# Main stage, TensorE stream: filler matmuls during the first laps of the edge loop to hold the array clock up, with the loop split into a warm and a plain part

A Trainium2 kernel in raw Bass, reviewed for correctness before it was run.

## The reference

~~~python
import numpy as np
import jax
import jax.numpy as jnp
def _softmax(x, axis=-1):
    return jax.nn.softmax(x, axis=axis)
def _gelu(x):
    return jax.nn.gelu(x, approximate=True)
def _silu(x):
    return jax.nn.silu(x)
def _sigmoid(x):
    return jax.nn.sigmoid(x)
def _layernorm(x, axis=-1, eps=1e-05):
    m = jnp.mean(x, axis=axis, keepdims=True)
    v = jnp.var(x, axis=axis, keepdims=True)
    return (x - m) / jnp.sqrt(v + eps)
def _scatter_add(tgt, idx, src, axis=0):
    return tgt.at[idx].add(src)
def _segment_sum(src, seg, n):
    return jax.ops.segment_sum(src, seg, n)
kernel_name = 'mk_gnn_ffn_d1_gnn_r8_fcd58c'
def setup_inputs(seed: int=0):
    np.random.seed(seed)
    _w = jnp.asarray
    def _rec_inputs():
        import jax
        import jax.numpy as jnp
        _gk = jax.random.key(seed)
        x = 3.789e-05 + 1 * jax.random.normal(jax.random.fold_in(_gk, 1), (12500, 256), jnp.float32)
        src = jax.random.randint(jax.random.fold_in(_gk, 2), (200000,), 0, 12500, jnp.int32)
        dst = jnp.minimum((12500 * jax.random.uniform(jax.random.fold_in(_gk, 3), (200000,)) ** 2.0).astype(jnp.int32), 99999)
        _o = jnp.argsort(dst, stable=True)
        src = src[_o]
        dst = dst[_o]
        edge_attr3_1x1 = jax.random.uniform(jax.random.fold_in(_gk, 12), (200000, 1, 1), jnp.float32, 0.0, 0.999998)
        return (x, src, dst, edge_attr3_1x1)
    x, src, dst, edge_attr3_1x1 = _rec_inputs()
    def _L0_gnn_setup():
        import jax, jax.numpy as jnp
        import numpy as np
        N, F_IN, H, OUT, E = (4000, 256, 4, 64, 64000)
        NEG_SLOPE = 0.2
        key = jax.random.key(seed)
        ks = jax.random.split(key, 7)
        return {'feat': jax.random.normal(ks[0], (N, F_IN), dtype=jnp.float32), 'dist': jax.random.uniform(ks[1], (E, 1, 1), dtype=jnp.float32), 'W': jax.random.normal(ks[2], (F_IN, H * OUT), dtype=jnp.float32) * (1.0 / np.sqrt(F_IN)), 'w_att_src': jax.random.normal(ks[3], (1, H, OUT), dtype=jnp.float32) * 0.1, 'w_att_dst': jax.random.normal(ks[4], (1, H, OUT), dtype=jnp.float32) * 0.1, 'src': jax.random.randint(ks[5], (E,), 0, N, dtype=jnp.int32), 'dst': jax.random.randint(ks[6], (E,), 0, N, dtype=jnp.int32)}
    _L0_gnn_all = _L0_gnn_setup()
    _L0_gnn_in = {k: v for k, v in _L0_gnn_all.items() if k in ('W', 'w_att_src', 'w_att_dst')}
    del _L0_gnn_all
    def _L0_ffn_setup():
        import jax, jax.numpy as jnp
        import numpy as np
        E, D, H, TOP_K = (6, 256, 256, 2)
        ROUTER_H = D // 2
        key = jax.random.key(seed)
        ks = jax.random.split(key, 12)
        s = 1.0 / np.sqrt(D)
        sh = 1.0 / np.sqrt(H)
        sr = 1.0 / np.sqrt(ROUTER_H)
        return {'features': jax.random.normal(ks[0], (8, 512, D), dtype=jnp.float32), 'router_w1': jax.random.uniform(ks[1], (D, ROUTER_H), jnp.float32, -s, s), 'router_b1': jnp.zeros((ROUTER_H,), jnp.float32), 'router_w2': jax.random.uniform(ks[2], (ROUTER_H, E), jnp.float32, -sr, sr), 'router_b2': jnp.zeros((E,), jnp.float32), 'expert_w1': jax.random.uniform(ks[3], (E, D, H), jnp.float32, -s, s), 'expert_b1': jnp.zeros((E, H), jnp.float32), 'expert_w2': jax.random.uniform(ks[4], (E, H, H), jnp.float32, -sh, sh), 'expert_b2': jnp.zeros((E, H), jnp.float32), 'expert_w3': jax.random.uniform(ks[5], (E, H, D), jnp.float32, -sh, sh), 'expert_b3': jnp.zeros((E, D), jnp.float32)}
    _L0_ffn_all = _L0_ffn_setup()
    _L0_ffn_in = {k: v for k, v in _L0_ffn_all.items() if k in ('router_w1', 'router_b1', 'router_w2', 'router_b2', 'expert_w1', 'expert_b1', 'expert_w2', 'expert_b2', 'expert_w3', 'expert_b3')}
    del _L0_ffn_all
    return {'x': x, 'src': src, 'dst': dst, 'edge_attr3_1x1': edge_attr3_1x1, 'L0_gnn_W': _L0_gnn_in['W'], 'L0_gnn_w_att_src': _L0_gnn_in['w_att_src'], 'L0_gnn_w_att_dst': _L0_gnn_in['w_att_dst'], 'L0_ffn_router_w1': _L0_ffn_in['router_w1'], 'L0_ffn_router_b1': _L0_ffn_in['router_b1'], 'L0_ffn_router_w2': _L0_ffn_in['router_w2'], 'L0_ffn_router_b2': _L0_ffn_in['router_b2'], 'L0_ffn_expert_w1': _L0_ffn_in['expert_w1'], 'L0_ffn_expert_b1': _L0_ffn_in['expert_b1'], 'L0_ffn_expert_w2': _L0_ffn_in['expert_w2'], 'L0_ffn_expert_b2': _L0_ffn_in['expert_b2'], 'L0_ffn_expert_w3': _L0_ffn_in['expert_w3'], 'L0_ffn_expert_b3': _L0_ffn_in['expert_b3']}
def reference(x, src, dst, edge_attr3_1x1, L0_gnn_W, L0_gnn_w_att_src, L0_gnn_w_att_dst, L0_ffn_router_w1, L0_ffn_router_b1, L0_ffn_router_w2, L0_ffn_router_b2, L0_ffn_expert_w1, L0_ffn_expert_b1, L0_ffn_expert_w2, L0_ffn_expert_b2, L0_ffn_expert_w3, L0_ffn_expert_b3):
    import jax
    import jax.numpy as jnp
    def _L0_gnn_ref(feat, dist, W, w_att_src, w_att_dst, src, dst):
        import jax, jax.numpy as jnp
        import numpy as np
        N, F_IN, H, OUT, E = (4000, 256, 4, 64, 64000)
        NEG_SLOPE = 0.2
        n = feat.shape[0]
        ft = (feat @ W).reshape(n, H, OUT)
        e_src = jnp.sum(ft * w_att_src, axis=-1, keepdims=True)
        e_dst = jnp.sum(ft * w_att_dst, axis=-1, keepdims=True)
        e = e_src[src] + e_dst[dst]
        e = jnp.where(e >= 0, e, NEG_SLOPE * e)
        emax = jax.ops.segment_max(e, dst, num_segments=n)
        ex = jnp.exp(e - emax[dst])
        denom = jax.ops.segment_sum(ex, dst, num_segments=n)
        a = ex / denom[dst] * dist
        m = ft[src] * a
        out = jax.ops.segment_sum(m, dst, num_segments=n)
        return out.reshape(n, H * OUT)
    def _L0_ffn_ref(features, router_w1, router_b1, router_w2, router_b2, expert_w1, expert_b1, expert_w2, expert_b2, expert_w3, expert_b3):
        import jax, jax.numpy as jnp
        import numpy as np
        E, D, H, TOP_K = (6, 256, 256, 2)
        ROUTER_H = D // 2
        rh = jax.nn.relu(features @ router_w1 + router_b1)
        expert_logits = jax.nn.softmax(rh @ router_w2 + router_b2, axis=-1)
        top_w, top_i = jax.lax.top_k(expert_logits, TOP_K)
        routing_weights = jax.nn.softmax(top_w, axis=-1)
        h1 = jax.nn.relu(jnp.einsum('bsd,edh->bseh', features, expert_w1) + expert_b1)
        h2 = jax.nn.relu(jnp.einsum('bseh,ehf->bsef', h1, expert_w2) + expert_b2)
        expert_out = jnp.einsum('bsef,efo->bseo', h2, expert_w3) + expert_b3
        sel = jnp.take_along_axis(expert_out, top_i[:, :, :, None], axis=2)
        combined = jnp.sum(sel * routing_weights[..., None], axis=2)
        return combined
    x = x + _L0_gnn_ref(_layernorm(x, axis=-1), edge_attr3_1x1, L0_gnn_W, L0_gnn_w_att_src, L0_gnn_w_att_dst, src, dst)
    x = x + _L0_ffn_ref(_layernorm(x, axis=-1)[None], L0_ffn_router_w1, L0_ffn_router_b1, L0_ffn_router_w2, L0_ffn_router_b2, L0_ffn_expert_w1, L0_ffn_expert_b1, L0_ffn_expert_w2, L0_ffn_expert_b2, L0_ffn_expert_w3, L0_ffn_expert_b3)[0]
    return x
_drawn_inputs = setup_inputs
def setup_inputs(seed=0):
    import zlib
    import numpy as np
    out = dict(_drawn_inputs(seed))
    spreads = {'L0_ffn_router_b1': (0.0, 0.1),
     'L0_ffn_router_b2': (0.0, 0.1),
     'L0_ffn_expert_b1': (0.0, 0.691),
     'L0_ffn_expert_b2': (0.0, 0.293),
     'L0_ffn_expert_b3': (0.0, 0.1)}
    factors = {}
    for name, (base, spread) in spreads.items():
        noise = np.random.default_rng([zlib.crc32(name.encode()), seed]).standard_normal(out[name].shape)
        drawn = base * np.exp(spread * noise) if base else spread * noise
        out[name] = jnp.asarray(drawn.astype(out[name].dtype))
    for name, factor in factors.items():
        out[name] = (out[name] * factor).astype(out[name].dtype)
    return out
~~~

## The kernel before

This version passed the check below.

Parts that the change does not touch are left out, as marked.

~~~python
import numpy as np
import concourse.bass as bass
from concourse import mybir
from contextlib import ExitStack
F32 = mybir.dt.float32
BF16 = mybir.dt.bfloat16
I32 = mybir.dt.int32
ALU = mybir.AluOpType
ACT = mybir.ActivationFunctionType
AX = mybir.AxisListType
P = 128
N, D = 12500, 256
HEADS, OUT = 4, 64
E = 200000
GT = 8
GE = GT * P
NG = -(-E // GE)
EP = NG * GE
NB = -(-N // P)
NBD = NB + 1
LASTROWS = N - (NB - 1) * P
NPAIR = NB // 2
ROW = D + 2 * HEADS
MSG = D + HEADS
NF = D + 3 * HEADS
NX = 6
RH = 128
RING = 4
AHEAD = 3
NCH = NG // RING
CI = 6
NI = NG + NB - 1
HI = CI // 2
NSLOT = NCH * CI
NW = NSLOT + 4
SUMS_AT = 0
LOOK_AT = SUMS_AT + 4 * NW
NODE_AT = LOOK_AT + 2 * NW
READY = NODE_AT + 2 * NW
NIT = NSLOT // HI
TURNS = 7
DUE = READY + NIT + 2
REL = DUE + NIT + 1
PLAN = REL + NG
HB = 7
NQ = NB // HB
ER = 98
EW = EP // ER
PAD_DST = 99999.0
EPS = 1e-5
SLOPE = 0.2
SPREAD = 60.0
AR = 16
WAITING = 4
TINY = 1e-37
YW = D + 8
TILE = 2 * P
NT = NBD - 1 + NX - 1
BEYOND = 65536.0
RSQRT_BITS = float(0x5f3759df)
assert NIT % TURNS == 0 and NG % RING == 0 and NQ * HB == NB and NQ % 2 == 0 and NCH * CI >= NI and EW == 2 * GE and NB % 2 == 0
def identity(nc, ident, done, count):
    nc.gpsimd.memset(ident[:, :], 0.0).then_inc(done, 1)
    nc.gpsimd.wait_ge(done, count + 1)
    nc.gpsimd.affine_select(out=ident[:, :], in_=ident[:, :], compare_op=ALU.not_equal, fill=1.0,
                            base=0, pattern=[[-1, P]], channel_multiplier=1).then_inc(done, 1)
class Steps:
    def __init__(self, engine, sem, base=0):
        self.engine, self.sem, self.base, self.n = engine, sem, base, 0
    def did(self, instruction):
        instruction.then_inc(self.sem, 1)
        self.n += 1
    def settle(self):
        self.engine.wait_ge(self.sem, self.base + self.n)
def layer_norm_steps(nc, st, raw, stats, mv, rs, normed, n, free=None):
    dve = nc.vector
    v, r, t, half_bits = rs
    for i in range(n):
# ... lines 79 to 108 left out
class EdgeRows:
    def __init__(self, nc, ctx):
        self.raw = ctx.enter_context(nc.sbuf_tensor("edge_raw", [ER, 2, EW], I32))
        self.rows = ctx.enter_context(nc.sbuf_tensor("edge_rows", [ER, 3, EW], F32))
        self.falls = ctx.enter_context(nc.sbuf_tensor("edge_falls", [ER, EW], F32))
        self.next_i = ctx.enter_context(nc.sbuf_tensor("edge_next_i", [ER, 1], I32))
        self.nxt = ctx.enter_context(nc.sbuf_tensor("edge_next", [ER, 1], F32))
        self.some = ctx.enter_context(nc.sbuf_tensor("edge_some", [ER, 2], F32))
        self.ones = ctx.enter_context(nc.sbuf_tensor("edge_ones", [ER, 1], F32))
        names = ("padded", "loaded", "next_in", "made", "stored", "steps", "compared", "counted")
        self.padded, self.loaded, self.next_in, self.made, self.stored, self.steps, self.compared, self.counted = [
            ctx.enter_context(nc.semaphore("er_" + n)) for n in names]
    def pad(self, v):
# ... lines 122 to 124 left out
        v.memset(self.next_i[:, :], int(PAD_DST)).then_inc(self.padded, 1)
    def load(self, nc, sp, src, dst, dist):
        full = (ER - 1) * EW
        rest = E - full
# ... lines 129 to 138 left out
    def convert_and_compare(self, dve, v):
# ... lines 140 to 149 left out
        st.settle()
        st.did(v.tensor_reduce(self.some[:, 0:1], self.falls[:, 0:EW - 1], AX.X, ALU.max))
        st.did(v.tensor_tensor(self.some[:, 1:2], rows[:, 1, EW - 1:EW], self.nxt[:, :], ALU.is_gt))
        st.settle()
        v.nop().then_inc(self.compared, 1)
        self.compare_steps = st.n
    def keep_order(self, dve, v, ps, unsorted):
        st = Steps(dve, self.steps, self.compare_steps)
        dve.wait_ge(self.counted, 1)
        st.did(v.tensor_reduce(self.nxt[0:1, :], ps[0:1, 0:2], AX.X, ALU.max))
        st.settle()
        st.did(v.tensor_scalar(unsorted[:, :], self.nxt[0:1, :], 0.5, None, ALU.is_gt))
        st.settle()
def sort_edges(nc, K, edges, sorted_edges):
    NT = EP // P
    with ExitStack() as ctx:
        sb = lambda n, s, d=F32: ctx.enter_context(nc.sbuf_tensor("so_" + n, s, d))
        rows, wide = K.edge.rows, sb("wide", [ER, EW, 4])
        less, count = sb("less", [ER, EW]), sb("count", [ER, NBD])
        ones, earlier = sb("ones", [P, P]), sb("earlier", [P, P])
        cursor = sb("cursor", [1, NBD])
        edge, reached, own, place = sb("edge", [P, 4]), sb("reached", [P, NBD + 1]), sb("own", [P, NBD]), sb("place", [P, NBD])
        at, at_i = sb("at", [P, 1]), sb("at_i", [P, 1], I32)
        ps = [ctx.enter_context(nc.psum_tensor(f"so_ps{i}", [P, 512], F32)) for i in range(2)]
        names = ("made", "steps", "counted", "summed", "edge_in", "owned", "placed", "to_place",
                 "scattered", "read_back", "split", "stored")
        made, steps, counted, summed, edge_in, owned, placed, to_place, scattered, read_back, split, stored = [
            ctx.enter_context(nc.semaphore("so_" + n)) for n in names]
        block = ctx.enter_context(nc.Block("sort_edges"))
        @block.sync
        def _(sp):
            unsorted = sp.value_load(K.unsorted[0:1, 0:1], min_val=0, max_val=1)
            with sp.If(unsorted > 0):
                sp.wait_ge(counted, 1)
                with sp.Fori(0, NT) as t:
                    sp.wait_ge(placed, t + 1)
                    with nc.allow_non_contiguous_dma(reason="one edge to a partition"):
# ... lines 187 to 194 left out
        def _(pool):
            unsorted = pool.value_load(K.unsorted[0:1, 0:1], min_val=0, max_val=1)
            with pool.If(unsorted > 0):
# ... lines 198 to 201 left out
                pool.sem_inc(placed, 1)
                with pool.Fori(0, NT) as t:
                    pool.wait_ge(to_place, t + 1)
                    pool.sem_inc(made, 1)
# ... lines 206 to 210 left out
        def _(pe):
            unsorted = pe.value_load(K.unsorted[0:1, 0:1], min_val=0, max_val=1)
            with pe.If(unsorted > 0):
                pe.wait_ge(made, 2)
                pe.wait_ge(counted, 1)
                nc.tensor.matmul(ps[0][0:1, 0:NBD], ones[0:ER, 0:1], count[:, :], start=True, stop=True)\
                  .then_inc(summed, 1)
                with pe.Fori(0, NT) as t:
                    pe.wait_ge(owned, t + 1)
                    nc.tensor.matmul(ps[1][:, 0:NBD], earlier[:, :], own[:, :], start=True, stop=False)
                    nc.tensor.matmul(ps[1][:, 0:NBD], ones[0:1, :], cursor[:, :], start=False, stop=True)
                    nc.tensor.matmul(ps[0][0:1, 0:NBD], ones[:, 0:1], own[:, :], start=True, stop=True)\
                      .then_inc(summed, 1)
# ... lines 224 to 266 left out
def exact_bounds(nc, K, table, sched):
    BIG = 3e38
    with ExitStack() as ctx:
        sb = lambda n, s, d=F32: ctx.enter_context(nc.sbuf_tensor("xb_" + n, s, d))
# ... lines 271 to 274 left out
        ps = ctx.enter_context(nc.psum_tensor("xb_ps", [P, 512], F32))
        names = ("row_in", "idx_in", "idx_seen", "gathered", "steps", "spread", "masked_", "done")
        row_in, idx_in, idx_seen, gathered, steps, spread, maxed, done = [
            ctx.enter_context(nc.semaphore("xb_" + n)) for n in names]
# ... lines 279 to 325 left out
        def _(dve):
# ... lines 327 to 329 left out
            with dve.If(far > 0):
# ... lines 331 to 333 left out
                PER = 4 + 2 * GT
# ... lines 335 to 368 left out
def edge_tables(nc, edges, K, sched, table, w):
    with ExitStack() as ctx:
        sb = lambda n, s, d=F32: ctx.enter_context(nc.sbuf_tensor("et_" + n, s, d))
# ... lines 372 to 389 left out
        banks = [ctx.enter_context(nc.psum_tensor(f"et_T{i}", [P, 512], F32)) for i in range(2)]
        psT = [b[:, 0:4 * ER].rearrange("p (j q) -> p j q", j=4) for b in banks]
        psB = ctx.enter_context(nc.psum_tensor("et_B", [P, 512], F32))
        psC = ctx.enter_context(nc.psum_tensor("et_C", [P, 512], F32))
        psD = [ctx.enter_context(nc.psum_tensor(f"et_D{i}", [P, 512], F32)) for i in range(2)]
        marked = ctx.enter_context(nc.semaphore("et_marked"))
        names = ("consts", "turned", "copied", "steps", "asked", "summed", "stored")
        consts, turned, copied, steps, asked, summed, stored = [
            ctx.enter_context(nc.semaphore("et_" + n)) for n in names]
        block = ctx.enter_context(nc.Block("edge_tables"))
        @block.sync
        def _(sp):
            for i in range(RING):
                sp.dma_start(K.drow[:, i, :], edges[1, i * GE:(i + 1) * GE].partition_broadcast(P)).then_inc(K.spread_row[i], 16)
            rw1, rb1, rw2, rb2 = w[0:4]
            sp.dma_start(K.r1[:, :, :], rw1.rearrange("(c p) n -> p c n", p=P)).then_inc(K.weights_in, 16)
            sp.dma_start(K.r2[:, :], rw2).then_inc(K.weights_in, 16)
            sp.dma_start(K.rb[:, :], rb1.rearrange("(p a) -> p a", a=1)).then_inc(K.weights_in, 16)
# ... lines 408 to 419 left out
        def _(pe):
# ... lines 421 to 435 left out
            nc.tensor.matmul(psC[0:1, 0:320], ones[0:NB, :], item_cmp[0:NB, :],
                             start=True, stop=True).then_inc(summed, 1)
            for ps, column in ((psD[0], in_second), (psD[1], in_first)):
                x = nc.tensor.matmul(ps[0:1, 0:320], column[0:NB, :], item_eq[0:NB, :], start=True, stop=True)
            x.then_inc(marked, 1)
            pe.wait_ge(asked, 3)
            nc.tensor.matmul(psB[0:1, 0:NG], ones[0:NB, :], group_cmp[0:NB, :],
                             start=True, stop=True).then_inc(summed, 1)
            pe.wait_ge(asked, 4)
            nc.tensor.matmul(psC[0:NPAIR, 0:1], K.every_second[0:NB, :], first[0:NB, 1:2],
                             start=True, stop=True).then_inc(summed, 1)
            pe.wait_ge(asked, 5)
            nc.tensor.matmul(psB[0:1, 0:2 * NCH], ones[0:NPAIR, :], pair_cmp[:, :],
                             start=True, stop=True).then_inc(summed, 1)
        @block.vector
        def _(dve):
# ... lines 452 to 512 left out
            st.settle()
            def column(at, words, i, of):
                st.did(v.tensor_copy(tab[:, at + i:at + words * NW:words], of))
            st.did(v.memset(tab[:, SUMS_AT:SUMS_AT + 1], float(NB)))
# ... lines 517 to 532 left out
def lookup_table(nc, K, table):
    with ExitStack() as ctx:
        sb = lambda n, s, d=F32: ctx.enter_context(nc.sbuf_tensor("lt_" + n, s, d))
# ... lines 536 to 538 left out
        ps = ctx.enter_context(nc.psum_tensor("lt_ps", [P, 512], F32))
        psb = ctx.enter_context(nc.psum_tensor("lt_psb", [P, 512], F32))
        steps, asked, turned = [ctx.enter_context(nc.semaphore("lt_" + n)) for n in ("steps", "asked", "turned")]
# ... lines 542 to 546 left out
        def _(pe):
            pe.wait_ge(asked, 1)
            nc.tensor.transpose(ps[0:8, 0:P], ends[:, :], K.ident[:, :]).then_inc(turned, 1)
            pe.wait_ge(asked, 2)
            nc.tensor.matmul(psb[:, 0:8], endT[:, :].broadcast_to([8, P]), K.ident[0:8, 0:8],
                             start=True, stop=True).then_inc(turned, 1)
        @block.vector
        def _(dve):
# ... lines 555 to 584 left out
def constants(nc, K, W, att_src, att_dst, src, dst, dist):
    with ExitStack() as ctx:
        sb = lambda n, s, d=F32: ctx.enter_context(nc.sbuf_tensor("c_" + n, s, d))
# ... lines 588 to 592 left out
        loaded, made, steps = [ctx.enter_context(nc.semaphore("c_" + n)) for n in names]
# ... lines 594 to 632 left out
def features(nc, x, K, table, edges):
    with ExitStack() as ctx:
        sb = lambda n, s, d=F32: ctx.enter_context(nc.sbuf_tensor("f_" + n, s, d))
# ... lines 636 to 641 left out
        psT = [ctx.enter_context(nc.psum_tensor(f"f_T{i}", [P, 512], F32)) for i in range(2)]
        psF = [ctx.enter_context(nc.psum_tensor(f"f_F{i}", [P, 512], F32)) for i in range(2)]
        psO = ctx.enter_context(nc.psum_tensor("f_O", [P, 512], F32))
        names = ("padded", "steps", "normed", "turned", "copied", "multiplied", "row_made", "scored")
        padded, steps, normed, turned, copied, multiplied, row_made, scored = [
            ctx.enter_context(nc.semaphore("f_" + n)) for n in names]
        loaded = [ctx.enter_context(nc.semaphore(f"f_loaded{h}")) for h in range(2)]
        stored = [ctx.enter_context(nc.semaphore(f"f_stored{h}")) for h in range(2)]
        block = ctx.enter_context(nc.Block("features"))
        LAST = NQ // 2 - 1
        STEPS = 3 * HB + 13
# ... lines 653 to 655 left out
        def _(sp):
            def load(q, h):
                sp.dma_start(xin[h][:, :, :], rows_of(x, q)).then_inc(loaded[h], 16)
            def freed(h, it):
# ... lines 660 to 689 left out
        def _(dve):
            def norm(q, h, it, first=False, extra=0):
                st = Steps(dve, steps, q * STEPS)
                dve.wait_ge(loaded[h], 16 * (it + 1) + extra)
# ... lines 694 to 737 left out
        def _(pe):
            def multiply(q, h, first=0):
                def turn(u):
                    k = (h * HB + u) % 2
                    for c in range(2):
# ... lines 743 to 768 left out
def main_stage(nc, K, table, x, sched, ydram, w, out):
    with ExitStack() as ctx:
        def sb(n, s, d=F32):
            return ctx.enter_context(nc.sbuf_tensor("m_" + n, s, d))
        def sem(n):
            return ctx.enter_context(nc.semaphore("m_" + n))
# ... lines 775 to 794 left out
        bank = lambda n: ctx.enter_context(nc.psum_tensor("m_" + n, [P, 512], F32))
# ... lines 796 to 818 left out
        def _(sp):
            sp.dma_start(plan[:, :], sched).then_inc(plan_in, 16)
            def spread(at, i):
                sp.dma_start(drow[:, i, :], K.edges[1, bass.ds(at, GE)].partition_broadcast(P))\
# ... lines 823 to 858 left out
        def _(dve):
            v = nc.vector
            HALF = GT // 2
# ... lines 862 to 865 left out
            groups = [dve.alloc_register(f"dve_group{i}") for i in range(3)]
            def fetch(q, k):
                dve.load(words[q], plan[0:1, bass.ds(k * 4 + SUMS_AT, 4)])
            def rows_of(q):
# ... lines 870 to 927 left out
            A_STEPS, L_STEPS = 11, 16
# ... lines 929 to 999 left out
            edge_onehot(0, 0)
            index = lambda r: dve.snap(r, min_val=0, max_val=NPAIR - 1)
            dve.reg_mov(done, 0)
            with nc.Fori(0, NIT // TURNS, engines=(mybir.EngineType.DVE,), hint_back_edge=True) as lap:
                for turn_of_lap in range(TURNS):
                    it = lap * TURNS + turn_of_lap
                    for i in range(HI):
                        item(it * HI + i, i)
                        if i == 0:
                            dve.load([ready_pairs], plan[0:1, bass.ds(it + READY, 1)])
                            ready_now = dve.snap(ready_pairs, min_val=0, max_val=NPAIR)
                            with dve.If(dve.snap(done, min_val=0, max_val=NPAIR) < ready_now):
                                take_sums(index(done), it * HI + 2)
                        if i == 2:
                            with dve.If(dve.snap(done, min_val=0, max_val=NPAIR) < ready_now):
                                normalize(index(done))
                                dve.reg_mov(done, index(done) + 1)
                    now = dve.snap(done, min_val=0, max_val=NPAIR)
                    dve.load([due_pairs], plan[0:1, bass.ds(it + DUE, 1)])
                    dve.reg_alu(due_now, due_pairs, 0, ALU.max)
                    due = dve.snap(due_now, min_val=0, max_val=NPAIR)
                    with dve.If(now < due):
                        with dve.Fori(now, due) as pair:
                            take_sums(dve.snap(pair, min_val=0, max_val=NPAIR - 1), it * HI + 4)
                            normalize(dve.snap(pair, min_val=0, max_val=NPAIR - 1))
                        dve.reg_mov(done, due)
            for i in range(2):
                before = dve.snap(words[i][0], min_val=0, max_val=NB)
                add_sums(NSLOT + i, before, (i + 1) % 3)
            now = dve.snap(done, min_val=0, max_val=NPAIR)
            with dve.If(now < NPAIR):
                with dve.Fori(now, NPAIR) as pair:
                    take_sums(dve.snap(pair, min_val=0, max_val=NPAIR - 1), NSLOT + 3)
                    normalize(dve.snap(pair, min_val=0, max_val=NPAIR - 1))
        @block.scalar
        def _(act):
            a = nc.scalar
            words = [[act.alloc_register(f"act_word{q}{i}") for i in range(2)] for q in range(3)]
            done, routed, ready_pairs, due_pairs, group_of, due_now = [
                act.alloc_register("act_" + n) for n in ("done", "routed", "ready", "due", "group", "due_now")]
            def fetch(q, k):
                act.load(words[q], plan[0:1, bass.ds(k * 2 + NODE_AT, 2)])
            def load_x(pair):
                act.dma_start(xb[:, :, :], x[bass.ds(pair * (2 * P), 2 * P), :]
                              .rearrange("(i p) n -> p i n", p=P)).then_inc(x_in, 16)
            def load_last_x():
                act.dma_start(xb[:, 0, :], x[(NB - 2) * P:(NB - 1) * P, :]).then_inc(x_in, 16)
                act.dma_start(xb[0:LASTROWS, 1, :], x[(NB - 1) * P:N, :]).then_inc(x_in, 16)
            def onehot(k, i, early=False):
                act.reg_alu(group_of, words[i][0], 0, ALU.max)
                g = act.snap(group_of, min_val=0, max_val=NG - 1)
                b = act.snap(words[i][1], min_val=0, max_val=NB)
                if early:
                    for r in range(i + 1):
# ... lines 1054 to 1086 left out
            def keep_logits(pair):
                act.wait_ge(logits, pair + 1)
                a.activation(K.lg[:, bass.ds((pair % NPAIR) * 2, 2), :], ps_logits[:, :, 0:NX], ACT.Copy).then_inc(lg_copied, 1)
            def route(pair):
                store_y(pair)
                copy_turned(pair)
                relu_router(pair)
                keep_logits(pair)
            count = lambda r: act.snap(r, min_val=0, max_val=NPAIR)
            index = lambda r: act.snap(r, min_val=0, max_val=NPAIR - 1)
            load_x(0)
            a.nop().then_inc(x1_stored, 16)
# ... lines 1099 to 1102 left out
            for i in range(3):
                fetch(i, i)
                onehot(i, i, early=True)
            fetch(0, 3)
            exp_item(0, 0)
            act.reg_mov(done, 0)
            act.reg_mov(routed, 0)
            with nc.Fori(0, NIT // TURNS, engines=(mybir.EngineType.Activation,), hint_back_edge=True) as lap:
                for turn_of_lap in range(TURNS):
                    it = lap * TURNS + turn_of_lap
                    for i in range(HI):
                        k = it * HI + i
                        exp_item(k + 1, (i + 1) % 3)
                        onehot(k + 3, i)
                        fetch((i + 1) % 3, k + 4)
                        if i == 0:
                            act.load([ready_pairs], plan[0:1, bass.ds(it + READY, 1)])
                            ready_now = count(ready_pairs)
                            with act.If(count(routed) < count(done)):
                                store_y(index(routed))
                                copy_turned(index(routed))
                        if i == 1:
                            with act.If(count(routed) < count(done)):
                                relu_router(index(routed))
                            with act.If(count(done) < ready_now):
                                guess(index(done))
                        if i == 2:
                            with act.If(count(routed) < count(done)):
                                keep_logits(index(routed))
                                act.reg_mov(routed, index(routed) + 1)
                            with act.If(count(done) < ready_now):
                                act.reg_mov(done, index(done) + 1)
                    now = count(done)
                    act.load([due_pairs], plan[0:1, bass.ds(it + DUE, 1)])
                    act.reg_alu(due_now, due_pairs, 0, ALU.max)
                    due = act.snap(due_now, min_val=0, max_val=NPAIR)
                    with act.If(now < due):
                        with act.Fori(now, due) as pair:
                            with act.If(count(routed) < pair):
                                route(index(routed))
                            act.reg_mov(routed, pair)
                            guess(act.snap(pair, min_val=0, max_val=NPAIR - 1))
                        act.reg_mov(done, due)
            now = count(done)
            with act.If(now < NPAIR):
                with act.Fori(now, NPAIR) as pair:
                    with act.If(count(routed) < pair):
                        route(index(routed))
                    act.reg_mov(routed, pair)
                    guess(act.snap(pair, min_val=0, max_val=NPAIR - 1))
                act.reg_mov(done, NPAIR)
            with act.If(count(routed) < NPAIR):
                route(index(routed))
            act.wait_ge(y_made, NPAIR)
            act.dma_start(out[(NB - 2) * P:(NB - 1) * P, :], x1[:, 0, :]).then_inc(x1_stored, 16)
            act.dma_start(out[(NB - 1) * P:N, :], x1[0:LASTROWS, 1, :]).then_inc(x1_stored, 16)
            act.wait_ge(x1_stored, 16 * (NPAIR + 2))
            act.wait_ge(y_stored, 16 * (NPAIR + 1))
            act.wait_ge(x_in, 16 * (NPAIR + 1))
        @block.tensor
        def _(pe):
            t = nc.tensor
            words = [[pe.alloc_register(f"pe_word{q}{i}") for i in range(2)] for q in range(3)]
            done, routed, ready_pairs, due_pairs, due_now = [
                pe.alloc_register("pe_" + n) for n in ("done", "routed", "ready", "due", "due_now")]
            def fetch(q, k):
                pe.load(words[q], plan[0:1, bass.ds(k * 2 + LOOK_AT, 2)])
            def look_up(k, i, b):
                pe.wait_ge(node_onehots, k + 1)
                for j in range(GT):
                    for n in range(3):
                        m = t.matmul(psE[i][:, 8 * j:8 * j + 8], by_node[i][:, j * P:(j + 1) * P],
                                     look_parts[:, bass.ds(b, 1), 8 * n:8 * n + 8].rearrange("p a n -> p (a n)"),
                                     start=(n == 0), stop=(n == 2))
                m.then_inc(looked_up, 1)
            def sum_up(k, i, half):
                for case, tiles in ((0, range(GT)), (1, range(GT // 2, GT)), (2, range(GT // 2))):
                    with pe.If(half == case):
                        pe.wait_ge(edge_onehots, k + 1)
                        pe.wait_ge(weighted, k + 1)
                        pe.wait_ge(added, k + 1)
                        for j in tiles:
                            m = t.matmul(psA[i][:, 0:MSG], by_edge[i][:, j, :], msg[i][:, j, :],
                                         start=(j == tiles[0]), stop=(j == tiles[-1]))
                        m.then_inc(summed, 1)
            def turn(pair):
                pe.wait_ge(y_made, pair + 1)
                for c in range(2):
                    for i in range(2):
                        m = t.transpose(psT[:, c * 2 * P + i * P:c * 2 * P + (i + 1) * P], y[:, i, c * P:(c + 1) * P],
                                        K.ident[:, :])
                m.then_inc(y_turned, 1)
            def router(pair):
                pe.wait_ge(y_copied, pair + 1)
                pe.wait_ge(lg_copied, pair + 1)
                for c in range(2):
                    m = t.matmul(psR[:, 0:2 * P], r1[:, c, :], yT[:, c, :], start=(c == 0), stop=(c == 1))
                m.then_inc(rh_made, 1)
            def score(pair):
                pe.wait_ge(rh_copied, pair + 1)
                pe.wait_ge(lg_copied, pair + 1)
                for i in range(2):
                    m = t.matmul(ps_logits[:, i, 0:NX], rhT[:, i * P:(i + 1) * P], r2[:, :], start=True, stop=True)
                m.then_inc(logits, 1)
            def route(pair):
                turn(pair)
                router(pair)
                score(pair)
            count = lambda r: pe.snap(r, min_val=0, max_val=NPAIR)
            index = lambda r: pe.snap(r, min_val=0, max_val=NPAIR - 1)
            pe.wait_ge(ready, 1)
            t.nop().then_inc(summed, 1)
            for i in (1, 2):
                t.matmul(psA[i][:, 0:MSG], sums[:, 0, 0:P], sums[:, 0, :], start=True, stop=True).then_inc(summed, 1)
            t.nop().then_inc(y_turned, 1)
            t.nop().then_inc(lg_copied, 1)
            pe.wait_ge(plan_in, 16)
            pe.wait_ge(look_steps, 7)
            pe.wait_ge(weights_in, 16 * ROUTER_LOADS)
            first = [pe.alloc_register(f"pe_first{i}") for i in range(2)]
            for i in range(2):
                pe.load([first[i]], plan[0:1, NODE_AT + 2 * i + 1:NODE_AT + 2 * i + 2])
                look_up(i, i, pe.snap(first[i], min_val=0, max_val=NB))
            fetch(0, 0)
            pe.reg_mov(done, 0)
            pe.reg_mov(routed, 0)
            with nc.Fori(0, NIT // TURNS, engines=(mybir.EngineType.PE,), hint_back_edge=True) as lap:
                for turn_of_lap in range(TURNS):
                    it = lap * TURNS + turn_of_lap
                    for i in range(HI):
                        k = it * HI + i
                        if i == 0:
                            pe.load([ready_pairs], plan[0:1, bass.ds(it + READY, 1)])
                            ready_now = count(ready_pairs)
                            with pe.If(count(routed) < count(done)):
                                turn(index(routed))
                        if i == 1:
                            with pe.If(count(routed) < count(done)):
                                router(index(routed))
                        if i == 2:
                            with pe.If(count(routed) < count(done)):
                                score(index(routed))
                                pe.reg_mov(routed, index(routed) + 1)
                            with pe.If(count(done) < ready_now):
                                pe.reg_mov(done, index(done) + 1)
                        half = pe.snap(words[i][0], min_val=0, max_val=2)
                        look_up(k + 2, (i + 2) % 3, pe.snap(words[i][1], min_val=0, max_val=NB))
                        sum_up(k, i, half)
                        fetch((i + 1) % 3, k + 1)
                    now = count(done)
                    pe.load([due_pairs], plan[0:1, bass.ds(it + DUE, 1)])
                    pe.reg_alu(due_now, due_pairs, 0, ALU.max)
                    due = count(due_now)
                    with pe.If(now < due):
                        with pe.Fori(now, due) as pair:
                            with pe.If(count(routed) < pair):
                                route(index(routed))
                            pe.reg_mov(routed, pair)
                        pe.reg_mov(done, due)
            now = count(done)
            with pe.If(now < NPAIR):
                with pe.Fori(now, NPAIR) as pair:
                    with pe.If(count(routed) < pair):
                        route(index(routed))
                    pe.reg_mov(routed, pair)
                pe.reg_mov(done, NPAIR)
            with pe.If(count(routed) < NPAIR):
                route(index(routed))
ROUTER_LOADS = 3
def experts(nc, K, ydram, w, out):
    eb = dict(zip(("ew1", "eb1", "ew2", "eb2", "ew3", "eb3"), w[4:10]))
    V = NB * NX
    HB2 = NB // 2
    SLOTS = NT * 2
    with ExitStack() as ctx:
        def sb(n, s, d=F32):
            return ctx.enter_context(nc.sbuf_tensor("x_" + n, s, d))
        def sem(n):
            return ctx.enter_context(nc.semaphore("x_" + n))
        w1, w2, w3 = [sb(n, [P, NX, 2, D]) for n in ("w1", "w2", "w3")]
        b1, b2, b3 = sb("b1", [P, NX, 2]), sb("b2", [P, NX, 2]), sb("b3", [P, NX, D])
        earlier, ones, tri = sb("earlier", [P, P], BF16), sb("ones", [P, P], BF16), sb("tri", [P, P])
        rev, rb2b = sb("rev", [P, NX]), sb("rb2b", [P, NX])
        pr, eq, pick1, pick2, gate, pos = [sb(n, [P, NB, NX]) for n in ("pr", "eq", "pick1", "pick2", "gate", "pos")]
        sel, before = sb("sel", [P, NB, NX], BF16), sb("before", [P, NB, NX], BF16)
        top1, top2, tot, g1, g2 = [sb(n, [P, NB]) for n in ("top1", "top2", "tot", "g1", "g2")]
        cnt, cntb = sb("cnt", [P, NX]), sb("cntb", [P, NX], BF16)
        size, rest, begin = sb("size", [P, NX]), sb("rest", [P, NX]), sb("begin", [P, NX])
        rest_i, at_i = sb("rest_i", [P, NX], I32), sb("at_i", [P, 2, NB], I32)
        at, low, high, tok = sb("at", [P, 2, NB]), sb("low", [P, 2, NB]), sb("high", [P, 2, NB]), sb("tok", [P, NB])
        col_i, col = sb("col_i", [P, SLOTS], I32), sb("col", [P, SLOTS])
        past, texp, texp_i = sb("past", [1, NT, NX - 1]), sb("texp", [1, NT]), sb("texp_i", [1, NT], I32)
        OH = 6
        low_oh = [sb(f"low_oh{i}", [P, P]) for i in range(OH)]
        high_oh = [sb(f"high_oh{i}", [P, SLOTS]) for i in range(OH)]
# ... lines 1298 to 1300 left out
        YR, CR = 8, 3
# ... lines 1302 to 1305 left out
        bank = lambda n: ctx.enter_context(nc.psum_tensor("x_" + n, [P, 512], F32))
# ... lines 1307 to 1321 left out
        WL = 3 * NX + 1 + 2 * NX
# ... lines 1323 to 1343 left out
        def _(pool):
# ... lines 1345 to 1362 left out
            def scatter(t):
# ... lines 1364 to 1366 left out
                for i in range(2):
                    g.indirect_dma_start(out, bass.IndirectOffsetOnAxis(ap=to_i[:, 2 * t + i:2 * t + i + 1], axis=0),
                                         con[t % CR][:, i, :], None, bounds_check=N - 1, oob_is_err=False,
                                         compute_op=ALU.add).then_inc(scattered, 16)
            pool.wait_ge(slots_made, 1)
# ... lines 1372 to 1382 left out
        def _(dve):
# ... lines 1384 to 1388 left out
            def pick(into, most):
# ... lines 1390 to 1392 left out
                st.settle()
                st.did(v.tensor_reduce(tot[:, :], three(eq), AX.X, ALU.max))
                st.settle()
                st.did(v.tensor_tensor(three(into), three(eq), wide(tot[:, :]), ALU.is_equal))
# ... lines 1397 to 1406 left out
            st.settle()
            st.did(v.tensor_reduce(top1[:, :], three(pr), AX.X, ALU.max))
            st.settle()
            st.did(v.tensor_tensor(three(pr), three(pr), wide(top1[:, :]), ALU.subtract))
# ... lines 1411 to 1418 left out
            st.settle()
            st.did(v.tensor_reduce(top1[:, :], three(pr), AX.X, ALU.max))
            st.settle()
            pick(pick1, top1)
            st.did(v.scalar_tensor_tensor(three(pr), three(pick1), -4.0, three(pr), ALU.mult, ALU.add))
            st.settle()
            st.did(v.tensor_reduce(top2[:, :], three(pr), AX.X, ALU.max))
            st.settle()
            st.did(v.tensor_tensor(g2[:, :], top2[:, :], top1[:, :], ALU.subtract))
# ... lines 1428 to 1540 left out
        def _(act):
# ... lines 1542 to 1560 left out
            def read(t):
                act.load([regs[t % 4]], texp_i[0:1, t:t + 1])
            def fetch(t, of, into, given, used):
                if t >= 2:
                    act.wait_ge(used, t - 1)
# ... lines 1566 to 1589 left out
        def _(pe):
# ... lines 1591 to 1597 left out
            for h in range(2):
                cut = slice(h * HB2 * NX, (h + 1) * HB2 * NX)
                t_.matmul(ps_pos[h][:, 0:HB2 * NX], earlier[:, :], cells(sel)[:, cut], start=True, stop=False)
                t_.matmul(ps_pos[h][:, 0:HB2 * NX], ones[0:NB, :], cells(before)[0:NB, cut], start=False, stop=True)
            t_.matmul(ps_size[:, 0:NX], ones[0:NB, :], cntb[0:NB, :], start=True, stop=True).then_inc(ranked, 1)
            for k in range(2 * NB):
                pe.wait_ge((low_by_pool, low_by_act, low_by_dve)[k % 3], k // 3 + 1)
                pe.wait_ge(high_made, k + 1)
                t_.matmul(ps_map[:, 0:SLOTS], low_oh[k % OH][:, :], high_oh[k % OH][:, :],
                          start=(k == 0), stop=(k == 2 * NB - 1)).then_inc(mapped, 1)
            def turn(t):
                pe.wait_ge(gathered[t % YR], 32 * (t // YR + 1))
                if t >= 2:
# ... lines 1611 to 1648 left out
def gnn_ffn_kernel(nc, x, src, dst, dist, W, att_src, att_dst, *rest):
    *w, out = rest
    K = Kept()
    edges = nc.dram_tensor("edges", [3, EP], F32).ap()
    sched = nc.dram_tensor("sched", [1, PLAN], I32).ap()
    table = nc.dram_tensor("table", [NB * P, ROW], F32).ap()
    ydram = nc.dram_tensor("ydram", [NB * P, YW], F32).ap()
    sorted_edges = nc.dram_tensor("sorted_edges", [EP, 4], F32).ap()
    K.edges = edges
    with ExitStack() as ctx:
        sb = lambda n, s, d=F32: ctx.enter_context(nc.sbuf_tensor(n, s, d))
# ... lines 1660 to 1667 left out
        K.gathered = [ctx.enter_context(nc.semaphore(f"gathered{i}")) for i in range(RING)]
        K.spread_row = [ctx.enter_context(nc.semaphore(f"spread_row{i}")) for i in range(RING)]
        K.weights_in = ctx.enter_context(nc.semaphore("weights_in"))
        K.dst_col, K.dist_col = sb("dst_col", [P, NG, GT]), sb("dist_col", [P, NG, GT])
        with ExitStack() as early:
            sb = lambda n, s, d=F32: early.enter_context(nc.sbuf_tensor(n, s, d))
# ... lines 1674 to 1685 left out
_INS = ["x", "src", "dst", "edge_attr3_1x1", "L0_gnn_W", "L0_gnn_w_att_src", "L0_gnn_w_att_dst"] + \
       ["L0_ffn_" + n for n in ("router_w1", "router_b1", "router_w2", "router_b2", "expert_w1", "expert_b1",
                                "expert_w2", "expert_b2", "expert_w3", "expert_b3")]
def kernel(**inputs):
# ... lines 1690 to 1693 left out
    for name in _INS:
        a = np.ascontiguousarray(inputs[name])
        arrays[f"in_{name}"] = a
        args.append(nc.dram_tensor(f"in_{name}", a.shape, mybir.dt.from_np(a.dtype), kind="ExternalInput").ap())
    args.append(nc.dram_tensor("out_0", (N, D), F32, kind="ExternalOutput").ap())
# ... lines 1699 to 1702 left out
~~~

## The change

TensorE waits on the other engines for much of each item, so its clock gate falls back to half rate. The change fills those waits in the first 10 of 14 laps with matmuls whose results nobody reads: 6 after each look-up and 14 after each full-group sum. They multiply the identity by the router weights and write the unused upper half of the look-up bank of the item in hand. The loop body becomes a function that is emitted once with the filler and once without it.

~~~diff
--- before.py
+++ after.py
@@ -38,8 +38,10 @@
 NODE_AT = LOOK_AT + 2 * NW
 READY = NODE_AT + 2 * NW
 NIT = NSLOT // HI
 TURNS = 7
+WARM_LAPS = 10
+AFTER_SUMS, AFTER_LOOK = 14, 6
 DUE = READY + NIT + 2
 REL = DUE + NIT + 1
 PLAN = REL + NG
 HB = 7
@@ -1174,9 +1176,13 @@
                         m = t.matmul(psE[i][:, 8 * j:8 * j + 8], by_node[i][:, j * P:(j + 1) * P],
                                      look_parts[:, bass.ds(b, 1), 8 * n:8 * n + 8].rearrange("p a n -> p (a n)"),
                                      start=(n == 0), stop=(n == 2))
                 m.then_inc(looked_up, 1)
-            def sum_up(k, i, half):
+            def keep_busy(i, n):
+                for _ in range(n):
+                    t.matmul(psE[i][:, 2 * P:4 * P], K.ident[:, :], r1[:, :, :].rearrange("p c n -> p (c n)"),
+                             start=True, stop=True)
+            def sum_up(k, i, half, warm):
                 for case, tiles in ((0, range(GT)), (1, range(GT // 2, GT)), (2, range(GT // 2))):
                     with pe.If(half == case):
                         pe.wait_ge(edge_onehots, k + 1)
                         pe.wait_ge(weighted, k + 1)
@@ -1184,8 +1190,10 @@
                         for j in tiles:
                             m = t.matmul(psA[i][:, 0:MSG], by_edge[i][:, j, :], msg[i][:, j, :],
                                          start=(j == tiles[0]), stop=(j == tiles[-1]))
                         m.then_inc(summed, 1)
+                        if warm and case == 0:
+                            keep_busy(i, AFTER_SUMS)
             def turn(pair):
                 pe.wait_ge(y_made, pair + 1)
                 for c in range(2):
                     for i in range(2):
@@ -1225,41 +1233,46 @@
                 look_up(i, i, pe.snap(first[i], min_val=0, max_val=NB))
             fetch(0, 0)
             pe.reg_mov(done, 0)
             pe.reg_mov(routed, 0)
-            with nc.Fori(0, NIT // TURNS, engines=(mybir.EngineType.PE,), hint_back_edge=True) as lap:
-                for turn_of_lap in range(TURNS):
-                    it = lap * TURNS + turn_of_lap
-                    for i in range(HI):
-                        k = it * HI + i
-                        if i == 0:
-                            pe.load([ready_pairs], plan[0:1, bass.ds(it + READY, 1)])
-                            ready_now = count(ready_pairs)
-                            with pe.If(count(routed) < count(done)):
-                                turn(index(routed))
-                        if i == 1:
-                            with pe.If(count(routed) < count(done)):
-                                router(index(routed))
-                        if i == 2:
-                            with pe.If(count(routed) < count(done)):
-                                score(index(routed))
-                                pe.reg_mov(routed, index(routed) + 1)
-                            with pe.If(count(done) < ready_now):
-                                pe.reg_mov(done, index(done) + 1)
-                        half = pe.snap(words[i][0], min_val=0, max_val=2)
-                        look_up(k + 2, (i + 2) % 3, pe.snap(words[i][1], min_val=0, max_val=NB))
-                        sum_up(k, i, half)
-                        fetch((i + 1) % 3, k + 1)
-                    now = count(done)
-                    pe.load([due_pairs], plan[0:1, bass.ds(it + DUE, 1)])
-                    pe.reg_alu(due_now, due_pairs, 0, ALU.max)
-                    due = count(due_now)
-                    with pe.If(now < due):
-                        with pe.Fori(now, due) as pair:
-                            with pe.If(count(routed) < pair):
-                                route(index(routed))
-                            pe.reg_mov(routed, pair)
-                        pe.reg_mov(done, due)
+            def laps(first, last, warm):
+                with nc.Fori(first, last, engines=(mybir.EngineType.PE,), hint_back_edge=True) as lap:
+                    for turn_of_lap in range(TURNS):
+                        it = lap * TURNS + turn_of_lap
+                        for i in range(HI):
+                            k = it * HI + i
+                            if i == 0:
+                                pe.load([ready_pairs], plan[0:1, bass.ds(it + READY, 1)])
+                                ready_now = count(ready_pairs)
+                                with pe.If(count(routed) < count(done)):
+                                    turn(index(routed))
+                            if i == 1:
+                                with pe.If(count(routed) < count(done)):
+                                    router(index(routed))
+                            if i == 2:
+                                with pe.If(count(routed) < count(done)):
+                                    score(index(routed))
+                                    pe.reg_mov(routed, index(routed) + 1)
+                                with pe.If(count(done) < ready_now):
+                                    pe.reg_mov(done, index(done) + 1)
+                            half = pe.snap(words[i][0], min_val=0, max_val=2)
+                            look_up(k + 2, (i + 2) % 3, pe.snap(words[i][1], min_val=0, max_val=NB))
+                            if warm:
+                                keep_busy(i, AFTER_LOOK)
+                            sum_up(k, i, half, warm)
+                            fetch((i + 1) % 3, k + 1)
+                        now = count(done)
+                        pe.load([due_pairs], plan[0:1, bass.ds(it + DUE, 1)])
+                        pe.reg_alu(due_now, due_pairs, 0, ALU.max)
+                        due = count(due_now)
+                        with pe.If(now < due):
+                            with pe.Fori(now, due) as pair:
+                                with pe.If(count(routed) < pair):
+                                    route(index(routed))
+                                pe.reg_mov(routed, pair)
+                            pe.reg_mov(done, due)
+            laps(0, WARM_LAPS, True)
+            laps(WARM_LAPS, NIT // TURNS, False)
             now = count(done)
             with pe.If(now < NPAIR):
                 with pe.Fori(now, NPAIR) as pair:
                     with pe.If(count(routed) < pair):
~~~

## The check

The check is the build for the chip, then a run in the instruction-level simulator with its race detector on. The run must end, and the outputs must be finite and agree with the reference within bounds. The ways it can end:

A. it passes
B. a data race: two accesses to the same memory (SBUF, PSUM or DRAM) that nothing orders, a PSUM bank conflict among them
C. a semaphore race: a wait that different increments can meet, or an increment or clear that is not ordered with a wait and can change what the wait sees
D. deadlock or hang: instructions wait on each other for ever, whether the build finds the cycle, the simulator stops, or the run times out
E. NaN or inf turns up in an output or on the way
F. wrong values: finite, but they differ from the reference by more than the check allows
G. a read of memory that was never written or still holds another tile's data, or an access out of bounds
H. the build refuses the kernel: no space, an operand or instruction that the hardware rules do not allow, or a check of the builder such as low-precision accumulation
I. the chip stops the program with an error

## The review, before the run

**Filler target.** `keep_busy(i, n)` writes `psE[i][:, 2 * P:4 * P]`, columns 256–511. `look_up` writes columns 0–63 of the same 2 KiB bank, on the same 128 partitions. No bytes are shared, but the bank and all four quadrants are. The Trainium skill's PSUM page says a TensorE write against a VectorE or ScalarE access collides per bank and quadrant, even at disjoint columns. Each filler therefore needs an order against the reader of `psE[i]`.

**Filler after the sums.** It follows `pe.wait_ge(weighted, k + 1)`. The messages of item k cannot be weighted before its looked-up scores are read, so the bank is free. The next real writer is `look_up(k + 3, i)` on TensorE itself. Safe.

**Filler after the look-up, k ≥ 1.** It runs before the `weighted` wait of item k, but the wait inside `look_up(k + 2, ...)` helps: `node_onehots >= k + 3`. In ScalarE's loop, trip k-1 issues `exp_item(k)` and then `onehot(k + 2)`. The increment therefore comes after `exp_item(k)`. That call either reads `psE[i]` or waits for the VectorE result made from it. This is ordered, through ScalarE's program order.

**Filler after the look-up, k = 0.** This place deserves the least trust.
- ScalarE's prelude runs `onehot(i, i, early=True)` for i = 0, 1, 2 and only then `exp_item(0, 0)`.
- `look_up(2, 2)` waits for `node_onehots >= 3`, which the prelude meets before `exp_item(0, 0)` is issued.
- TensorE then runs `keep_busy(0, 6)` on bank `psE[0]`.
- Item 0's scores lie in that bank, and their reader has been free to start only since `looked_up` reached 1.
- Between `look_up(0, 0)` and this filler, TensorE waits on nothing that follows that read. The waits are `node_onehots` at 2 and 3, and the `done`/`routed` branches are not taken.
- The old code reused `psE[0]` only in trip 1, after `sum_up(0)` had waited for `weighted >= 1`.

`laps(0, WARM_LAPS, True)` starts at lap 0, so this trip is included. In time the read may well be over first, but no semaphore says so. A detector that works by order and by bank reports it. One that compares bytes, or only simulated overlap, may not.

The existing code suggests that banks matter here. `router` waits for `lg_copied` before writing `psR`, which makes sense if `ps_logits` shares its bank.

**Written bits.** Each filler has `start=True, stop=True` and clears the bank's bits. No look-up group is open in `psE[i]` then, since each closes at `n == 2`. The look-up data are not erased. Safe.

**Shapes and dtypes.** `r1` flattens to 2 × 128 = 256 columns, which matches 2P. The output fits one bank. `K.r1` is loaded by a plain DMA from fp32, and `K.ident` transposes fp32 `y`, so both operands should be fp32. The `weights_in` wait precedes the loop. The declaration of the local `r1` is not shown.

**Semaphore counts.** The fillers neither increment nor wait. `looked_up` and `summed` still rise once per item.

**Loop split.** NG = 196, NCH = 49, NSLOT = 294, NIT = 98, giving 14 laps. The ranges 0–10 and 10–14 cover them once. `words`, `done` and `routed` live in registers across both loops. The parameter `first` shadows the register list, which is not used afterwards.

**Build and run length.** The TensorE body is emitted twice. Register pressure from the second loop is a small risk. At most 10 × 21 × 20 = 4200 extra matmuls is acceptable.

**Numerics.** Nobody reads columns 256–511, so outputs are unchanged unless the first item's read is disturbed.

Chances: A 36%, B 54%, C 1%, D 2%, E 1%, F 1%, G 1%, H 3%, I 1%.

Forecast: B

## The result

The version failed with a data race.

~~~text
PsumBankConflict: PSUM bank conflict (core 0): PE WRITE(m_E0) and the earlier DVE READ(m_E0) both use PSUM bank 3, partitions 0-31, and nothing orders them: the earlier instruction is DVE instruction #580 and engine PE is only synchronized with DVE instructions through #579. Two engines may not access one 2048-byte PSUM bank within the same 32-partition quadrant at the same time, reads included and whether or not their bytes overlap (here partitions 0-127 on DVE and 0-127 on PE): the bank is one single-ported RAM per partition and the hardware does not arbitrate. On trn2 the NEFF runs to completion and NRT reports TRAINIUM_NC_ERROR_TYPE_PSUM_COLLISION (NRT_EXEC_COMPLETED_WITH_ERR, code 1004), a colliding read can return corrupted data and a colliding Activation or DVE write is mostly dropped; measured for every pairing of a PE write, an Activation read or write and a DVE read or write in one block, clean across quadrants and across banks. Order the two with a semaphore wait, or put them on different banks. (neuron-cc's scheduler fences such pairs, in a pass concourse does not run; Tile serializes the accesses to each PSUM bank.)
Prior Instruction I-7316 : DVE TensorTensor out=[dt.float32@m_z0_set:[[64, 128], [1, 64]]] in=[dt.float32@m_E0_set:[[512, 128], [1, 64]], dt.float32@rows_set:R[DVE_tmp_7325][[8448, 128], [264, 8], [1, 8]]] op=AluOpType.add  update:S[m_z_added]++1
Current Instruction I-14970 :  PE Matmult out=[dt.float32@m_E0_set+256:[[512, 128], [1, 256]]] in=[dt.float32@r1_set:[[256, 128], [1, 256]], dt.float32@ident_set:[[128, 128], [1, 128]]] start_tensor_calc=True stop_tensor_calc=True tile_size=(128, 128) tile_position=(0, 0) 
~~~

## The repair

A later version passed the same check. Against the failing version:

~~~diff
--- before.py
+++ after.py
@@ -34,19 +34,19 @@
 NSLOT = NCH * CI
 NW = NSLOT + 4
 SUMS_AT = 0
 LOOK_AT = SUMS_AT + 4 * NW
 NODE_AT = LOOK_AT + 2 * NW
 READY = NODE_AT + 2 * NW
 NIT = NSLOT // HI
 TURNS = 7
 WARM_LAPS = 10
-AFTER_SUMS, AFTER_LOOK = 14, 6
+FULL_BUSY, HALF_BUSY = 22, 7
 DUE = READY + NIT + 2
 REL = DUE + NIT + 1
 PLAN = REL + NG
 HB = 7
 NQ = NB // HB
 ER = 98
 EW = EP // ER
 PAD_DST = 99999.0
 EPS = 1e-5
@@ -1158,47 +1158,48 @@
             act.wait_ge(y_made, NPAIR)
             act.dma_start(out[(NB - 2) * P:(NB - 1) * P, :], x1[:, 0, :]).then_inc(x1_stored, 16)
             act.dma_start(out[(NB - 1) * P:N, :], x1[0:LASTROWS, 1, :]).then_inc(x1_stored, 16)
             act.wait_ge(x1_stored, 16 * (NPAIR + 2))
             act.wait_ge(y_stored, 16 * (NPAIR + 1))
             act.wait_ge(x_in, 16 * (NPAIR + 1))
         @block.tensor
         def _(pe):
             t = nc.tensor
+            flat = lambda a: a.rearrange("p c n -> p (c n)")
             words = [[pe.alloc_register(f"pe_word{q}{i}") for i in range(2)] for q in range(3)]
             done, routed, ready_pairs, due_pairs, due_now = [
                 pe.alloc_register("pe_" + n) for n in ("done", "routed", "ready", "due", "due_now")]
             def fetch(q, k):
                 pe.load(words[q], plan[0:1, bass.ds(k * 2 + LOOK_AT, 2)])
             def look_up(k, i, b):
                 pe.wait_ge(node_onehots, k + 1)
                 for j in range(GT):
                     for n in range(3):
                         m = t.matmul(psE[i][:, 8 * j:8 * j + 8], by_node[i][:, j * P:(j + 1) * P],
                                      look_parts[:, bass.ds(b, 1), 8 * n:8 * n + 8].rearrange("p a n -> p (a n)"),
                                      start=(n == 0), stop=(n == 2))
                 m.then_inc(looked_up, 1)
             def keep_busy(i, n):
                 for _ in range(n):
-                    t.matmul(psE[i][:, 2 * P:4 * P], K.ident[:, :], r1[:, :, :].rearrange("p c n -> p (c n)"),
-                             start=True, stop=True)
+                    m = t.matmul(psA[i][:, MSG:512], K.ident[:, :], flat(r1[:, :, :])[:, 0:512 - MSG], start=True, stop=True)
+                return m
             def sum_up(k, i, half, warm):
                 for case, tiles in ((0, range(GT)), (1, range(GT // 2, GT)), (2, range(GT // 2))):
                     with pe.If(half == case):
                         pe.wait_ge(edge_onehots, k + 1)
                         pe.wait_ge(weighted, k + 1)
                         pe.wait_ge(added, k + 1)
                         for j in tiles:
                             m = t.matmul(psA[i][:, 0:MSG], by_edge[i][:, j, :], msg[i][:, j, :],
                                          start=(j == tiles[0]), stop=(j == tiles[-1]))
+                        if warm:
+                            m = keep_busy(i, FULL_BUSY if case == 0 else HALF_BUSY)
                         m.then_inc(summed, 1)
-                        if warm and case == 0:
-                            keep_busy(i, AFTER_SUMS)
             def turn(pair):
                 pe.wait_ge(y_made, pair + 1)
                 for c in range(2):
                     for i in range(2):
                         m = t.transpose(psT[:, c * 2 * P + i * P:c * 2 * P + (i + 1) * P], y[:, i, c * P:(c + 1) * P],
                                         K.ident[:, :])
                 m.then_inc(y_turned, 1)
             def router(pair):
                 pe.wait_ge(y_copied, pair + 1)
@@ -1250,20 +1251,18 @@
                                     router(index(routed))
                             if i == 2:
                                 with pe.If(count(routed) < count(done)):
                                     score(index(routed))
                                     pe.reg_mov(routed, index(routed) + 1)
                                 with pe.If(count(done) < ready_now):
                                     pe.reg_mov(done, index(done) + 1)
                             half = pe.snap(words[i][0], min_val=0, max_val=2)
                             look_up(k + 2, (i + 2) % 3, pe.snap(words[i][1], min_val=0, max_val=NB))
-                            if warm:
-                                keep_busy(i, AFTER_LOOK)
                             sum_up(k, i, half, warm)
                             fetch((i + 1) % 3, k + 1)
                         now = count(done)
                         pe.load([due_pairs], plan[0:1, bass.ds(it + DUE, 1)])
                         pe.reg_alu(due_now, due_pairs, 0, ALU.max)
                         due = count(due_now)
                         with pe.If(now < due):
                             with pe.Fori(now, due) as pair:
                                 with pe.If(count(routed) < pair):
~~~

## Which parts matter

Each of these was run through the same check:

- only the part of the repair at lines 1167 to 1167 (from `words = [[pe.alloc_register(f"pe_word{q}{i}") for i in range(2)] for q`) of the failing version: failed with a data race, as before
- only the part of the repair at lines 1259 to 1260 (from `if warm:`) of the failing version: passed the check

## Why

**The lines.** The fault is the first of the two filler calls:

`if warm:`
`    keep_busy(i, AFTER_LOOK)`

It stands after `look_up(k + 2, (i + 2) % 3, ...)` and before `sum_up(k, i, half, warm)`. `keep_busy` writes `psE[i][:, 2 * P:4 * P]`, the upper half of the bank that holds item k's looked-up scores in columns 0 to 63.

**What the tool names.** The writer is a PE matmul at `m_E0_set+256`, 256 columns wide, with `r1` and `ident` as operands. That is a filler matmul; both filler calls have this form, and the part run below picks out the one after the look-up. The reader is a DVE add over `m_E0_set`, 64 columns, which produces `m_z0_set` and increments `m_z_added`. It takes the scores out of the bank. No bytes are shared, but both use bank 3 on partitions 0 to 127. PE is synchronized with DVE through #579, and the read is #580, so PE's waits stop one instruction short.

**Why no wait covers it.** The PE code shown contains no wait that names `z_added`; the declarations of the semaphores are left out. PE can learn indirectly that the scores were read, for example by `pe.wait_ge(weighted, k + 1)` inside `sum_up` or through ScalarE's program order behind `node_onehots`. The filler comes before the first of these.

For k = 0 the second fails too:
1. PE runs `look_up(0, 0)` and `look_up(1, 1)` in its prelude. The first frees the DVE read of `psE[0]`.
2. In its first trip PE runs `look_up(2, 2)`, which waits for `node_onehots >= 3`.
3. ScalarE's prelude runs `onehot(i, i, early=True)` for i = 0, 1, 2 before `exp_item(0, 0)`. As far as the printed code shows, the value 3 therefore says nothing about item 0's scores.
4. PE runs `keep_busy(0, 6)` on `psE[0]`.

For k ≥ 1 ScalarE issues `exp_item(k)` before `onehot(k + 2)`. The wait for `node_onehots >= k + 3` then probably covers the read. The bodies of both helpers are left out, so this is inferred.

The earlier version first wrote `psE[0]` again at `look_up(3, 0)` in trip k = 1, after `sum_up(0, ...)` had waited for `weighted >= 1`.

**The repair.** Deleting only `if warm:` and `keep_busy(i, AFTER_LOOK)` passed the check. That is a cure: the unordered write is gone. The filler after the sums, still in `psE[i]`, passed with it. It runs after the `weighted` wait, and the next real writer of that bank is PE itself.

Adding only the line `flat = lambda a: ...` failed as before. It is a helper and has nothing to do with the fault.

The rest was not run alone:
- The filler moves to `psA[i][:, MSG:512]`.
- It moves ahead of `m.then_inc(summed, 1)`.
- The counts become `FULL_BUSY` and `HALF_BUSY`.

The passing part run shows that none of this is needed for the check. It makes up for the deleted filler and puts all of it after the `edge_onehots`, `weighted` and `added` waits and before the increment of `summed`. The 252 columns fit the bank beside the 260 of `MSG`.

**Not settled.** The message names bank E0 but no trip; k = 0 is the reading of the code. A version that omits the after-look filler only for the first item was not run.

## On a chip

It can do harm on a chip if the filler and the DVE read meet in time: the Trainium skill's PSUM page and the tool message both say that a PE write against a DVE read in one bank and quadrant raises PSUM_COLLISION (status 1004) and can corrupt the read, even at disjoint columns. The read could then give wrong attention scores for that item. Whether the two really overlap in time is not shown.

## The review in hindsight

The forecast was right, and so was the place, the filler after the look-up; the trip, k = 0, is not named by the message. The deciding step was: "`look_up(2, 2)` waits for `node_onehots >= 3`, which the prelude meets before `exp_item(0, 0)` is issued." It set the value waited for against the order in which ScalarE produces it, and found that the prelude breaks the pattern that holds in the loop. Treating the whole bank as the shared object, not the bytes, was the other half. In the passing part run the filler after the sums, still in `psE`, also passed the check, as the review expected.

One step is firmer than its support: for k ≥ 1 the review says the filler "is ordered, through ScalarE's program order". That depends on what `exp_item` waits for, and its body is not printed. Neither the message nor the part runs test it. The 36% for a pass seems to come from doubt about whether the detector works by bank. The skill's rule on disjoint columns, which the review itself cites, could have carried more weight there.

## What to carry to other kernels

Filler or dummy matmuls are real PSUM writes. For each one, find the accesses by other engines to that bank and quadrant before and after it, whatever columns they touch, and name the wait that orders each against the filler. Where that order is only indirect, work it out separately for the first trips, because a prelude may raise a semaphore before the event that it implies in the steady loop. A place already enclosed by the bank's own waits and increments is a good candidate, but check there too that no accumulation group is open in the bank, since a filler with `start=True` clears its written bits.
